# A change to a kernel

A Trainium2 kernel in Tile for eight cores. Each change is traced through the code before it is run; then its result is given, and at the end why.

## The inputs

From the reference program:

~~~python
kernel_name = 'mk_adaln_d1_jaxref_r8_784c1a'
~~~

The reference program's inputs, by name, type and shape, before any split over the cores:

~~~text
L0_attn_x: bfloat16 [4, 512, 128]
L0_attn_Wq: bfloat16 [128, 128]
L0_attn_Wk: bfloat16 [128, 128]
L0_attn_Wv: bfloat16 [128, 128]
L0_attn_Wg: bfloat16 [128, 128]
L0_attn_Wo: bfloat16 [128, 128]
L0_attn_gn_w: bfloat16 [128]
L0_attn_gn_b: bfloat16 [128]
L0_ffn_W1: bfloat16 [8, 128, 256]
L0_ffn_b1: bfloat16 [8, 256]
L0_ffn_W3: bfloat16 [8, 128, 256]
L0_ffn_b3: bfloat16 [8, 256]
L0_ffn_W2: bfloat16 [8, 256, 128]
L0_ffn_b2: bfloat16 [8, 128]
L0_ffn_Wg: bfloat16 [128, 8]
L0_ffn_bg: bfloat16 [8]
L0_ffn_Wf: bfloat16 [128, 128]
L0_ffn_bf: bfloat16 [128]
L0_c: bfloat16 [4, 128]
L0_wmod: bfloat16 [128, 768]
~~~

## The kernel

This version passes the check below.

~~~python
import numpy as np
import ml_dtypes
from concourse import bass, mybir
from concourse.libnrt import PhysicalAddress, get_dma_mask_from_physical, logical_to_physical_core_id
F32 = mybir.dt.float32
BF16 = mybir.dt.bfloat16
ALU = mybir.AluOpType
ACTF = mybir.ActivationFunctionType
PSUM = bass.MemoryType.PSUM
_BD = ("core_a", "core_b")
def input_shard_spec():
    return {
        "L0_attn_x": (_BD, None, None),
        "L0_c": (_BD, None),
    }
def _tables():
    bf = ml_dtypes.bfloat16
    P = np.arange(128)
    head = P // 8
    d = P % 8
    ident = np.eye(128)
    perm = np.zeros((128, 128))
    for h in range(16):
        for i in range(4):
            perm[h * 8 + i + 4, h * 8 + i] = -1.0
            perm[h * 8 + i, h * 8 + i + 4] = 1.0
    same = (head[:, None] == head[None, :]).astype(np.float64)
    b8 = same / 8.0
    cent = ident - b8
    mean = np.full((128, 128), 1.0 / 128.0)
    causal = (P[:, None] % 32 <= np.arange(32)[None, :]).astype(np.float64)
    smask = (((P % 32) // 8)[:, None] == np.arange(4)[None, :]).astype(np.float64)
    con1 = np.concatenate([ident, perm, cent], axis=1)
    con2 = np.concatenate(
        [np.repeat(smask, 32, axis=1), ident - mean, mean, b8] + [causal] * 8 + [same, same], axis=1
    )
    inv = 1.0 / 10000.0 ** (np.arange(0, 8, 2) / 8.0)
    f = inv[d % 4]
    gam = 1.0 - 2.0 ** (-5.0 - head)
    lg = np.log(gam)
    def tab(t, sign, scale):
        ang = t[None, :] * f[:, None]
        w = np.exp(sign * t[None, :] * lg[:, None]) * scale
        return np.stack([np.cos(ang) * w, np.sin(ang) * w], axis=1)
    t = np.arange(256, dtype=np.float64)
    q = tab(t, 1.0, 8 ** -0.5)
    k = tab(t, -1.0, 1.0)
    rope = np.stack([k, q], axis=1).reshape(128, 1024)
    dyn = np.zeros((2, 128, 768))
    dyn[0, :, 0:128] = ident
    dyn[1, :, 128:256] = ident
    pk = tab(t - 256.0, -1.0, 1.0)
    dyn[1, :, 256:] = pk.transpose(2, 1, 0).reshape(128, 512)
    return con1.astype(bf), con2.astype(bf), rope.astype(bf), dyn.reshape(256, 768).astype(bf)
def kernel(tc, ins, outs):
    nc = tc.nc
    con1_np, con2_np, rope_np, dyn_np = _tables()
    con1_d = nc.inline_tensor(con1_np, name="kcon1")
    con2_d = nc.inline_tensor(con2_np, name="kcon2")
    rope_d = nc.inline_tensor(rope_np, name="krope")
    dyn_d = nc.inline_tensor(dyn_np, name="kdyn")
    with tc.tile_pool(name="wp", bufs=1) as wp, tc.tile_pool(name="pp", bufs=1, space=PSUM) as pp:
        def sb(shape, dt, name, tag=None, bufs=None):
            if tag is None:
                return wp.tile(shape, dt, name=name)
            return wp.tile(shape, dt, name=name, tag=tag, bufs=bufs)
        def bank(i, name, shape=(128, 512)):
            return pp.tile(list(shape), F32, name=name, tag="bank%d" % i)
        V, S, G, T = nc.vector, nc.scalar, nc.gpsimd, nc.tensor
        mm = T.matmul
        with tc.manual_schedule():
            x = sb([128, 2, 2, 128], BF16, "x")
            cT = sb([128, 1], BF16, "cT")
            con1 = sb([128, 384], BF16, "con1")
            wmod = sb([128, 768], BF16, "wmod")
            wk = sb([128, 128], BF16, "wk")
            wq = sb([128, 128], BF16, "wq")
            dyn = sb([128, 768], BF16, "dyn")
            rope = sb([128, 2, 2, 256], BF16, "rope")
            wv = sb([128, 128], BF16, "wv")
            wg = sb([128, 128], BF16, "wg")
            con2 = sb([128, 1024], BF16, "con2")
            ld = nc.sync.dma_start
            ld(out=x[:], in_=ins["L0_attn_x"][0].rearrange("(k p j) d -> p k j d", k=2, j=2))
            ld(out=cT[:], in_=ins["L0_c"].rearrange("o d -> d o"))
            ld(out=con1[:], in_=con1_d[:, :])
            ld(out=wv[:], in_=ins["L0_attn_Wv"][:, :])
            ld(out=rope[:].rearrange("p a b c -> p (a b c)"), in_=rope_d[:, :])
            ld(out=con2[:], in_=con2_d[:, :])
            half = S.partition_id() % 2
            S.dma_start(out=dyn[:], in_=dyn_d[bass.ds(half * 128, 128), :])
            S.preload_act_table_set("natural_log_exp_and_others")
            G.dma_start(out=wmod[:], in_=ins["L0_wmod"][:, :])
            G.dma_start(out=wk[:], in_=ins["L0_attn_Wk"][:, :])
            G.dma_start(out=wg[:], in_=ins["L0_attn_Wg"][:, :])
            G.dma_start(out=wq[:], in_=ins["L0_attn_Wq"][:, :])
            ident, perm, cent = con1[:, 0:128], con1[:, 128:256], con1[:, 256:384]
            sel = [dyn[:, 0:128], dyn[:, 128:256]]
            smask = con2[:, 0:128].rearrange("p (s j) -> p s j", s=4)
            cen2, mean2, b8 = con2[:, 128:256], con2[:, 256:384], con2[:, 384:512]
            emask = con2[:, 512:1024]
            same = con2[:, 768:896]
            wo = sb([128, 128], BF16, "wo")
            gnw = sb([128, 1], BF16, "gnw")
            gnb = sb([128, 1], BF16, "gnb")
            fg = sb([128, 8], BF16, "fg")
            b1 = sb([128, 8, 2], BF16, "b1")
            b3 = sb([8, 256], BF16, "b3")
            bgz = sb([128, 8], BF16, "bgz")
            bf = sb([1, 128], BF16, "bf")
            bfz = sb([128, 128], BF16, "bfz")
            b2 = sb([8, 128], BF16, "b2")
            w1 = sb([128, 8, 256], BF16, "w1")
            w3 = sb([128, 8, 256], BF16, "w3")
            w2 = sb([128, 8, 2, 128], BF16, "w2")
            wf = sb([128, 128], BF16, "wf")
            epsc = sb([128, 1], F32, "epsc")
            onec = sb([128, 1], F32, "onec")
            ones = sb([128, 256], BF16, "ones")
            vblk = sb([128, 8, 4, 4, 8], BF16, "vblk")
            V.memset(ones[:], 1.0)
            V.memset(epsc[:], 1e-5)
            V.memset(onec[:], 1.0)
            V.memset(bgz[:], 0.0)
            V.memset(bfz[:], 0.0)
            V.memset(vblk[:], 0.0)
            near = sb([128, 3, 256], BF16, "near")
            far = sb([128, 4, 256], BF16, "far")
            V.memset(near[:], 0.0)
            V.memset(far[:], 0.0)
            b3z = sb([128, 256], BF16, "b3z")
            b1z = sb([128, 256], BF16, "b1z")
            b1r = sb([2, 256], BF16, "b1r")
            G.memset(b1z[:], 0.0)
            sbz = sb([128, 15], BF16, "sbz")
            G.memset(b3z[:], 0.0)
            G.memset(sbz[:], 0.0)
            ld(out=wo[:], in_=ins["L0_attn_Wo"][:, :])
            ld(out=gnb[:], in_=ins["L0_attn_gn_b"].rearrange("(d o) -> d o", o=1))
            ld(out=gnw[:], in_=ins["L0_attn_gn_w"].rearrange("(d o) -> d o", o=1))
            ld(out=wf[:], in_=ins["L0_ffn_Wf"][:, :])
            ld(out=w3[:], in_=ins["L0_ffn_W3"].rearrange("e d h -> d e h"))
            ld(out=w1[:], in_=ins["L0_ffn_W1"].rearrange("e d h -> d e h"))
            ld(out=b3[:], in_=ins["L0_ffn_b3"][:, :])
            ld(out=b1r[:], in_=ins["L0_ffn_b1"][0:2, :])
            ld(out=b1[:], in_=ins["L0_ffn_b1"].rearrange("e (p b) -> p e b", b=2))
            ld(out=fg[:], in_=ins["L0_ffn_Wg"][:, :])
            ld(out=bgz[0:1, :], in_=ins["L0_ffn_bg"].rearrange("(o e) -> o e", o=1))
            ld(out=bf[:], in_=ins["L0_ffn_bf"].rearrange("(o d) -> o d", o=1))
            ld(out=w2[:], in_=ins["L0_ffn_W2"].rearrange("e (p b) o -> p e b o", b=2))
            ld(out=b2[:], in_=ins["L0_ffn_b2"][:, :])
            dum = [bank(2, "dum")]
            def keep_warm(n):
                for _ in range(n):
                    mm(dum[0][:, 0:256], ones[:, 0:128], ones[:], start=True, stop=True, skip_group_check=True)
            keep_warm(14)
            cc = sb([128, 1], F32, "cc")
            ce = sb([128, 3], F32, "ce")
            scf = sb([128, 1], F32, "scf")
            sc = sb([128, 2], BF16, "sc")
            st = sb([128, 4, 6], F32, "st")
            mv = sb([128, 4, 2], F32, "mv")
            x4 = x[:].rearrange("p k j d -> p (k j) d")
            V.tensor_scalar(cc[:], cT[:], -80.0, None, ALU.max)
            S.activation(ce[:, 0:1], cc[:], ACTF.Exp, scale=-1.0)
            lnv = sb([128, 4], F32, "lnv")
            rs = sb([128, 4], F32, "rs")
            def rstd(k):
                S.activation(lnv[:, k::2], mv[:, k::2, 1], ACTF.Ln, bias=epsc[:])
                return lambda: S.activation(rs[:, k::2], lnv[:, k::2], ACTF.Exp, scale=-0.5)
            xn = sb([128, 2, 2, 128], BF16, "xn")
            xn4 = xn[:].rearrange("p k j d -> p (k j) d")
            def norm(t):
                V.tensor_scalar(
                    xn4[:, t, :], x4[:, t, :], mv[:, t, 0:1], rs[:, t:t + 1], ALU.subtract, ALU.mult
                )
            V.bn_stats(st[:, 0, :], x4[:, 0, :])
            V.bn_stats(st[:, 2, :], x4[:, 2, :])
            V.bn_aggr(mv[:, 0, :], st[:, 0, :])
            V.bn_aggr(mv[:, 2, :], st[:, 2, :])
            S.activation(ce[:, 1:2], ce[:, 0:1], ACTF.Ln, bias=onec[:])
            exp02 = rstd(0)
            S.activation(ce[:, 2:3], ce[:, 1:2], ACTF.Exp, scale=-1.0)
            exp02()
            V.bn_stats(st[:, 1, :], x4[:, 1, :])
            V.bn_stats(st[:, 3, :], x4[:, 3, :])
            V.bn_aggr(mv[:, 1, :], st[:, 1, :])
            V.bn_aggr(mv[:, 3, :], st[:, 3, :])
            exp13 = rstd(1)
            exp13()
            V.tensor_tensor(sc[:, 0:1], cc[:], ce[:, 2:3], ALU.mult)
            V.tensor_tensor(scf[:], cc[:], ce[:, 2:3], ALU.mult)
            norm(0)
            norm(2)
            V.tensor_tensor(sc[:, 1:2], scf[:], sc[:, 0:1], ALU.subtract)
            norm(1)
            norm(3)
            pw1 = bank(1, "pw1")
            mm(pw1[:, 0:256], wk[:], con1[:, 0:256], start=True, stop=True)
            keep_warm(2)
            kqT = sb([128, 2, 2, 128], BF16, "kqT")
            pmod = bank(0, "pmod")
            for i, j in enumerate((0, 1, 3, 4)):
                mm(pmod[:, i:i + 1], wmod[:, j * 128:(j + 1) * 128], sc[:, 0:1], start=True, stop=(j not in (1, 4)))
                if j in (1, 4):
                    mm(pmod[:, i:i + 1], ident, ones[:, 0:1], start=False, stop=True)
            mod = sb([128, 4], F32, "mod")
            S.copy(mod[:], pmod[:, 0:4])
            pw2 = bank(7, "pw2")
            keep_warm(2)
            vgT = sb([128, 2, 128], BF16, "vgT")
            S.copy(kqT[:, 0].rearrange("p r d -> p (r d)"), pw1[:, 0:256])
            gabs = sb([128, 129], F32, "gabs")
            gsgn = sb([128, 129], F32, "gsgn")
            gr = sb([128, 129], F32, "gr")
            pxt = [bank(3, "pxt0"), bank(5, "pxt1")]
            pxp = bank(6, "pxp")
            hm = sb([128, 256], BF16, "hm")
            hp = sb([128, 2, 128], BF16, "hp")
            for j in range(2):
                for k in range(2):
                    mm(pxt[j][:, 0:128], xn[:, k, j, :], sel[k], start=(k == 0), stop=(k == 1))
            for j in range(2):
                mm(pxp[:, 128 * j:128 + 128 * j], xn[:, 0, j, :], ident, start=True, stop=True)
            pmg = bank(4, "pmg")
            for k in range(2):
                mm(pmg[:, 0:1], wmod[:, 256:384], sc[:, k:k + 1], start=(k == 0), stop=(k == 1))
            for k in range(2):
                mm(
                    pmg[:, 1:129], sc[:, k:k + 1].to_broadcast([128, 128]), wmod[:, 640:768],
                    start=(k == 0), stop=(k == 1),
                )
            pw1q = bank(1, "pw1q")
            mm(pw1q[:, 0:256], wq[:], con1[:, 0:256], start=True, stop=True)
            mm(pw2[:, 0:128], wv[:], cent, start=True, stop=True)
            mm(pw2[:, 128:256], wg[:], ident, start=True, stop=True)
            S.activation(hm[:, 0::2], pxt[0][:, 0:128], ACTF.Identity, bias=mod[:, 0:1], scale=mod[:, 1:2])
            V.tensor_scalar(hm[:, 1::2], pxt[1][:, 0:128], mod[:, 1:2], mod[:, 0:1], ALU.mult, ALU.add)
            S.activation(gabs[:], pmg[:, 0:129], ACTF.Abs, scale=2.0)
            S.copy(kqT[:, 1].rearrange("p r d -> p (r d)"), pw1q[:, 0:256])
            S.copy(vgT[:].rearrange("p a d -> p (a d)"), pw2[:, 0:256])
            S.activation(
                hp[:].rearrange("p j k -> p (j k)"), pxp[:, 0:256], ACTF.Identity,
                bias=mod[:, 0:1], scale=mod[:, 1:2],
            )
            V.tensor_scalar(gsgn[:], pmg[:, 0:129], 0.0, 0.5, ALU.is_ge, ALU.subtract)
            V.scalar_tensor_tensor(gr[:], gabs[:], 0.5, gsgn[:], ALU.max, ALU.mult)
            keep_warm(2)
            G.tensor_copy(sbz[:, 7:8], mod[:, 2:3])
            xc = sb([128, 4, 128], BF16, "xc")
            for t in range(4):
                G.tensor_scalar(xc[:, t, :], x4[:, t, :], mv[:, t, 0:1], None, ALU.subtract)
            wog = sb([128, 128], BF16, "wog")
            G.tensor_scalar(wog[:], wo[:], gr[:, 0:1], None, ALU.mult)
            pk = bank(4, "pk")
            pq = bank(5, "pq")
            pgt = bank(3, "pgt")
            gcl = sb([128, 256], F32, "gcl")
            for r in range(2):
                mm(pk[:, r * 256:r * 256 + 256], kqT[:, 0, r, :], hm[:], start=True, stop=True)
            for r in range(2):
                mm(pq[:, r * 256:r * 256 + 256], kqT[:, 1, r, :], hm[:], start=True, stop=True)
            pvr = bank(1, "pvr")
            mm(pgt[:, 0:256], vgT[:, 1, :], hm[:], start=True, stop=True)
            graw = sb([128, 256], F32, "graw")
            S.copy(graw[:], pgt[:, 0:256])
            wvs = vgT[:, 0, :].rearrange("p (g s e) -> p g s e", g=4, s=4)
            for c in range(8):
                for s in range(4):
                    mm(
                        pvr[32 * s:32 * s + 32, 32 * c:32 * c + 32], hm[:, 32 * c:32 * c + 32], wvs[:, :, s, :],
                        start=True, stop=True,
                    )
            pkp = bank(6, "pkp")
            for j in range(2):
                mm(
                    pkp[:, j * 256:j * 256 + 256], hp[:, j, :], kqT[:, 0].rearrange("p r d -> p (r d)"),
                    start=True, stop=True,
                )
            pv = bank(7, "pv")
            for j in range(2):
                mm(pv[:, 256 + j * 128:384 + j * 128], hp[:, j, :], vgT[:, 0, :], start=True, stop=True)
            for t in range(2):
                mm(pv[:, t * 128:t * 128 + 128], hm[:, t * 128:t * 128 + 128], vgT[:, 0, :], start=True, stop=True)
            keep_warm(3)
            km = sb([128, 2, 256], BF16, "km")
            kr = sb([128, 256], BF16, "kr")
            kz = sb([128, 8, 4, 32], BF16, "kz")
            qm = sb([128, 2, 256], BF16, "qm")
            qr = sb([128, 256], BF16, "qr")
            V.tensor_tensor(km[:].rearrange("p a b -> p (a b)"), pk[:], rope[:, 0].rearrange("p a b -> p (a b)"), ALU.mult)
            V.tensor_tensor(qm[:].rearrange("p a b -> p (a b)"), pq[:], rope[:, 1].rearrange("p a b -> p (a b)"), ALU.mult)
            V.tensor_tensor(kr[:], km[:, 0, :], km[:, 1, :], ALU.add)
            G.tensor_tensor(qr[:], qm[:, 0, :], qm[:, 1, :], ALU.add)
            V.tensor_tensor(
                kz[:],
                kr[:].rearrange("p (c j) -> p c j", c=8).unsqueeze(2).to_broadcast([128, 8, 4, 32]),
                smask.unsqueeze(1).to_broadcast([128, 8, 4, 32]),
                ALU.mult,
            )
            kp = sb([128, 2, 2, 128], BF16, "kp")
            V.tensor_tensor(kp[:].rearrange("p j r d -> p (j r d)"), pkp[:], dyn[:, 256:768], ALU.mult)
            vt = sb([128, 4, 128], BF16, "vt")
            sg = sb([128, 256], F32, "sg")
            kt = sb([128, 2, 128], BF16, "kt")
            def vcopy(s):
                r = slice(32 * s, 32 * s + 32)
                S.copy(vblk[r, :, :, s, :], pvr[r, 0:256].rearrange("p (c g e) -> p c g e", c=8, g=4))
            vcopy(0)
            vcopy(1)
            S.copy(vt[:].rearrange("p t d -> p (t d)"), pv[:])
            pkt = pp.tile([128, 2, 128], BF16, name="pkt", tag="bank0")
            for t in range(2):
                T.transpose(pkt[:, t, :], kr[:, t * 128:(t + 1) * 128], ident)
            S.copy(kt[:], pkt[:])
            vcopy(2)
            vcopy(3)
            gate = sb([128, 256], F32, "gate")
            gnbf = sb([128, 1], F32, "gnbf")
            gbz = sb([128, 256], BF16, "gbz")
            b1f = sb([128, 8, 2], F32, "b1f")
            G.tensor_copy(gnbf[:], gnb[:])
            G.tensor_scalar(gcl[:], graw[:], -80.0, None, ALU.max)
            psc = [bank(i, "psc%d" % g) for g, i in enumerate((3, 4, 5, 7))]
            for c in range(8):
                for g in range(4):
                    r = slice(32 * g, 32 * g + 32)
                    cs = slice(32 * c, 32 * c + 32)
                    mm(psc[g][:, cs], kz[r, c].rearrange("p s j -> p (s j)"), qr[r, cs], start=True, stop=True)
            for t in range(2):
                for g in range(4):
                    r = slice(32 * g, 32 * g + 32)
                    if t == 1 and g == 3:
                        continue
                    mm(psc[g][:, 256 + t * 128:384 + t * 128], kt[r, t, :], vt[r, t, :], start=True, stop=True)
            pst = bank(0, "pst")
            n = 0
            for j in range(2):
                for r in range(2):
                    mm(pst[:, 0:128], kp[:, j, r, :], vt[:, 2 + j, :], start=(n == 0), stop=(n == 3))
                    n += 1
            pwo = bank(1, "pwo")
            mm(pwo[:, 0:128], wog[:], ident, start=True, stop=True)
            mm(pwo[:, 128:256], wog[:], cen2, start=True, stop=True)
            woL = sb([128, 2, 128], BF16, "woL")
            keep_warm(3)
            at = sb([128, 4, 512], BF16, "at")
            sts = sb([128, 128], BF16, "sts")
            ats3 = sb([128, 384], BF16, "ats3")
            ats2 = sb([128, 512], BF16, "ats2")
            V.tensor_tensor(at[:, 0, :], psc[0][:], emask, ALU.mult)
            S.copy(ats3[:], psc[3][:, 0:384])
            G.tensor_tensor(at[:, 3, 0:384], ats3[:], emask[:, 0:384], ALU.mult)
            S.copy(ats2[:], psc[2][:])
            S.activation(sg[:], gcl[:], ACTF.Exp, scale=-1.0)
            S.activation(sg[:], sg[:], ACTF.Ln, bias=onec[:])
            S.activation(sg[:], sg[:], ACTF.Exp, scale=-1.0)
            V.tensor_tensor(at[:, 1, :], psc[1][:], emask, ALU.mult)
            V.tensor_tensor(at[:, 2, :], ats2[:], emask, ALU.mult)
            V.tensor_tensor(sts[:], pst[:, 0:128], same, ALU.mult)
            V.tensor_tensor(gate[:], gcl[:], sg[:], ALU.mult)
            wfg = sb([128, 128], BF16, "wfg")
            G.tensor_tensor(wfg[:], wf[:], gr[:, 1:129], ALU.mult)
            G.tensor_tensor(bfz[0:1, :], bf[:], gr[0:1, 1:129], ALU.mult)
            G.tensor_scalar(gbz[:], gate[:], gnbf[:], None, ALU.mult)
            pob = bank(6, "po")
            po = pob[:, 0:256]
            for n, gs in enumerate(((0,), (1, 3), (2,))):
                for g in gs:
                    for t in range(2):
                        lo = t * 128 + g * 32 + 32
                        if lo < 256:
                            mm(
                                po[:, lo:256], at[:, g, 256 + t * 128:384 + t * 128], qr[:, lo:256],
                                start=(n == 0 and t == 0), stop=False, skip_group_check=True,
                            )
                if n == 2:
                    mm(po, sts[:], qr[:], start=False, stop=False, skip_group_check=True)
                for g in gs:
                    r = slice(32 * g, 32 * g + 32)
                    for c in range(8):
                        cs = slice(32 * c, 32 * c + 32)
                        mm(
                            po[r, cs], vblk[:, c, g].rearrange("p s e -> p (s e)"), at[:, g, cs],
                            start=False, stop=(n == 2), skip_group_check=True,
                        )
            sq = sb([128, 256], BF16, "sq")
            S.activation(sq[:], po, ACTF.Square)
            S.copy(woL[:].rearrange("p a d -> p (a d)"), pwo[:, 0:256])
            az = sb([128, 256], BF16, "az")
            V.scalar_tensor_tensor(az[:], po, gnw[:], gate[:], ALU.mult, ALU.mult)
            w1v = w1[:].rearrange("p e (h b) -> p e b h", b=2)
            w3v = w3[:].rearrange("p e (h b) -> p e b h", b=2)
            pb = bank(4, "pb")
            def shift3(e):
                mm(
                    pb[0:8, 0:256], sbz[:, 7 - e:15 - e], w3[:, e, :],
                    start=(e == 0), stop=(e == 7), skip_group_check=True,
                )
            for e in range(3):
                shift3(e)
            pfb = bank(7, "pf")
            pf = pfb[:, 0:256].rearrange("p (j d) -> p j d", j=2)
            for j in range(2):
                for k in range(2):
                    mm(pf[:, j, :], sel[k], x[:, k, j, :], start=(j == 0 and k == 0), stop=False, skip_group_check=True)
                mm(pf[:, j, :], ones[:, 0:128], bfz[:], start=False, stop=False, skip_group_check=True)
            pvar = bank(0, "pvar")
            mm(pvar[:, 0:256], b8, sq[:], start=True, stop=True)
            pwf = bank(5, "pwf")
            w2T = sb([128, 4, 128], BF16, "w2T")
            w2g = sb([128, 2, 2, 128], BF16, "w2g")
            for i in range(4):
                mm(pwf[:, i * 128:i * 128 + 128], w2[:, 6 + i // 2, i % 2, :], ident, start=True, stop=True)
            for e in range(3, 8):
                shift3(e)
            lv = sb([128, 256], F32, "lv")
            rz = sb([128, 256], BF16, "rz")
            S.activation(lv[:], pvar[:, 0:256], ACTF.Ln, bias=epsc[:])
            S.activation(rz[:], lv[:], ACTF.Exp, scale=-0.5)
            z = sb([128, 256], BF16, "z")
            V.tensor_tensor(z[:], az[:], rz[:], ALU.mult)
            V.tensor_tensor(b3z[0:8, :], pb[0:8, 0:256], b3[:], ALU.add)
            pxc = bank(1, "pxc")
            xcv = pxc[:, 0:256].rearrange("d (p j) -> d j p", j=2)
            for j in range(2):
                for k in range(2):
                    mm(
                        xcv[:, j, :], xc[:, 2 * k + j, :], sel[k],
                        start=(j == 0 and k == 0), stop=False, skip_group_check=True,
                    )
            mm(pxc[:, 0:256], woL[:, 1, :], gbz[:], start=False, stop=False, skip_group_check=True)
            S.copy(w2T[:].rearrange("p i h -> p (i h)"), pwf[:])
            mm(pxc[:, 0:256], woL[:, 1, :], z[:], start=False, stop=True, skip_group_check=True)
            pwg = bank(5, "pwg")
            for i in range(4):
                mm(pwg[:, i * 128:i * 128 + 128], w2T[:, i, :], wfg[:], start=True, stop=True)
            for j in range(2):
                mm(pf[:, j, :], gbz[:, j::2], woL[:, 0, :], start=False, stop=False, skip_group_check=True)
                mm(pf[:, j, :], z[:, j::2], woL[:, 0, :], start=False, stop=False, skip_group_check=True)
            sq2 = sb([128, 256], BF16, "sq2")
            S.activation(sq2[:], pxc[:, 0:256], ACTF.Square)
            ax = sb([128, 256], BF16, "ax")
            V.tensor_scalar(ax[:], pxc[:, 0:256], mod[:, 3:4], None, ALU.mult)
            V.tensor_copy(w2g[:].rearrange("p e b d -> p (e b d)"), pwg[:])
            pv2 = bank(6, "pv2")
            mm(pv2[:, 0:256], mean2, sq2[:], start=True, stop=True)
            b1v = b1z[:].rearrange("p (h b) -> p b h", b=2)
            b3v = b3z[:].rearrange("p (h b) -> p b h", b=2)
            p1s, p3s, h3s, us, hss = {}, {}, {}, {}, {}
            def bias3(e):
                p3 = p3s[e] = bank(3 + 2 * (e % 2), "p3")
                for b in range(2):
                    mm(
                        p3[:, b * 256:b * 256 + 256], b3v[:, b, :], ident[:, e:e + 1].to_broadcast([128, 256]),
                        start=(b == 0), stop=False, skip_group_check=True,
                    )
            def bias1(e):
                p1 = p1s[e] = bank(4 + 2 * (e % 2), "p1")
                for b in range(2):
                    mm(
                        p1[:, b * 256:b * 256 + 256], b1v[:, b, :], ident[:, e:e + 1].to_broadcast([128, 256]),
                        start=(b == 0), stop=False, skip_group_check=True,
                    )
            bias3(0)
            pb2 = bank(2, "pb2")
            for e in range(2):
                mm(
                    pb2[0:2, 0:256], sbz[:, 7 - e:9 - e], w1[:, e, :],
                    start=(e == 0), stop=False, skip_group_check=True,
                )
            for e in range(2, 8):
                for b in range(2):
                    i = 256 + 2 * e + b
                    mm(
                        pb2[:, i:i + 1], w1v[:, e, b, :], sbz[:, 7:8],
                        start=False, stop=True, skip_group_check=True,
                    )
            l2 = sb([128, 256], F32, "l2")
            r2 = sb([128, 256], BF16, "r2")
            S.activation(l2[:], pv2[:, 0:256], ACTF.Ln, bias=epsc[:])
            S.activation(r2[:], l2[:], ACTF.Exp, scale=-0.5)
            S.preload_act_table_set("silu_and_others")
            h2 = sb([128, 256], BF16, "h2")
            V.tensor_tensor(h2[:], ax[:], r2[:], ALU.mult)
            bias3(1)
            V.tensor_tensor(
                b1f[:, 2:8].rearrange("p e b -> p (e b)"), pb2[:, 260:272],
                b1[:, 2:8].rearrange("p e b -> p (e b)"), ALU.add,
            )
            V.tensor_tensor(b1z[0:2, :], pb2[0:2, 0:256], b1r[:], ALU.add)
            pmx = bank(0, "pmx")
            def up3(e):
                for b in range(2):
                    mm(
                        p3s[e][:, b * 256:b * 256 + 256], w3v[:, e, b, :], h2[:],
                        start=False, stop=(b == 1), skip_group_check=True,
                    )
            def up1(e):
                pre = e < 2
                if not pre:
                    p1s[e] = bank(4 + 2 * (e % 2), "p1")
                for b in range(2):
                    mm(
                        p1s[e][:, b * 256:b * 256 + 256], w1v[:, e, b, :], h2[:],
                        start=not pre, stop=True, skip_group_check=True,
                    )
            def h3copy(e, eng=None):
                h3 = h3s[e] = sb([128, 2, 256], BF16, "h3", tag="h3", bufs=3)
                (eng or S.copy)(h3[:].rearrange("p b k -> p (b k)"), p3s[e][:])
            def umul(e, bs=(0, 1)):
                if 0 in bs:
                    us[e] = sb([128, 2, 256], BF16, "u", tag="u", bufs=3)
                if e < 2:
                    V.tensor_tensor(
                        us[e][:].rearrange("p b k -> p (b k)"), p1s[e][:], h3s[e][:].rearrange("p b k -> p (b k)"),
                        ALU.mult,
                    )
                    return
                for b in bs:
                    sl = slice(b * 256, b * 256 + 256)
                    V.scalar_tensor_tensor(
                        us[e][:, b, :], p1s[e][:, sl], b1f[:, e, b:b + 1], h3s[e][:, b, :], ALU.add, ALU.mult
                    )
            def act(e, bs=None):
                if bs is None or bs == 0:
                    hss[e] = sb([128, 2, 256], BF16, "hs", tag="hs", bufs=3)
                if bs is None:
                    S.activation(hss[e][:], us[e][:], ACTF.Silu)
                else:
                    S.activation(hss[e][:, bs, :], us[e][:, bs, :], ACTF.Silu)
            ess, pes = {}, {}
            def down(e):
                if e % 2 == 0:
                    pes[e // 2] = bank(1 + (e // 2) % 2, "pe")
                pe = pes[e // 2][:].rearrange("p (e j d) -> p e j d", e=2, j=2)
                for j in range(2):
                    for b in range(2):
                        mm(pe[:, e % 2, j, :], hss[e][:, b, j::2], w2[:, e, b, :], start=(b == 0), stop=(b == 1))
            def evac(i, eng, part=None):
                if not part:
                    ess[i] = sb([128, 2, 2, 128], BF16, "es", tag="es", bufs=3)
                o = ess[i][:].rearrange("p e j d -> p (e j d)")
                sl = slice(0, 512) if part is None else slice(part * 256, part * 256 + 256)
                eng(o[:, sl], pes[i][:, sl])
            dgs = {}
            def diag(i):
                dg = dgs[i] = sb([128, 2, 2, 128], BF16, "dg", tag="dg", bufs=3)
                for j in range(2):
                    G.tensor_tensor(
                        dg[:, :, j, :],
                        wgt[:, j, 2 * i:2 * i + 2].unsqueeze(2).to_broadcast([128, 2, 128]),
                        ident.unsqueeze(1).to_broadcast([128, 2, 128]),
                        ALU.mult,
                    )
            def mix(i):
                for e in range(2):
                    for j in range(2):
                        mm(
                            pmx[:, j * 128:j * 128 + 128], ess[i][:, e, j, :], dgs[i][:, e, j, :],
                            start=False, stop=(i == 2 and e == 1), skip_group_check=True,
                        )
            hws = {}
            def scale(e, b, eng):
                if b == 0:
                    hws[e] = sb([128, 2, 256], BF16, "hw%d" % e)
                eng.tensor_tensor(hws[e][:, b, :], hss[e][:, b, :], wb[:, e - 6, :], ALU.mult)
            def last(e, bs=(0, 1)):
                for b in bs:
                    for j in range(2):
                        mm(
                            pf[:, j, :], hws[e][:, b, j::2], w2g[:, e - 6, b, :],
                            start=False, stop=(e == 7 and b == 1), skip_group_check=True,
                        )
            mx = sb([128, 2, 8], F32, "mx")
            dl = sb([128, 2, 8], F32, "dl")
            keep = sb([128, 2, 8], F32, "keep")
            th = sb([128, 2, 8], F32, "th")
            den = sb([128, 2, 8], F32, "den")
            ee = sb([128, 2, 8], F32, "ee")
            ssum = sb([128, 2], F32, "ssum")
            wgt = sb([128, 2, 8], BF16, "wgt")
            wT = sb([8, 256], BF16, "wT")
            pwt = pmx[0:8, 0:256]
            wb = sb([128, 2, 256], BF16, "wb")
            pwb = [
                bk[:, 256:512].rearrange("h (p j) -> h j p", j=2) for bk in (pmx, pfb)
            ]
            up3(0)
            up3(1)
            bias1(0)
            up1(0)
            bias1(1)
            up1(1)
            plb = bank(2, "pl")
            pl = plb[:, 0:16].rearrange("p (j e) -> p j e", j=2)
            for j in range(2):
                mm(pl[:, j, :], h2[:, j::2], fg[:], start=(j == 0), stop=False, skip_group_check=True)
                mm(
                    pl[:, j, :], sbz[:, 7:8].to_broadcast([128, 128]), fg[:],
                    start=False, stop=False, skip_group_check=True,
                )
                mm(pl[:, j, :], ones[:, 0:128], bgz[:], start=False, stop=True, skip_group_check=True)
            h3copy(0, V.tensor_copy)
            h3copy(1)
            umul(0)
            bias3(2)
            up3(2)
            umul(1)
            up1(2)
            act(0)
            bias3(3)
            up3(3)
            for j in range(2):
                V.max(mx[:, j, :], pl[:, j, :])
            V.tensor_tensor(dl[:], pl, mx[:, :, 0:1].to_broadcast([128, 2, 8]), ALU.subtract)
            V.tensor_tensor(keep[:], pl, mx[:, :, 1:2].to_broadcast([128, 2, 8]), ALU.is_ge)
            h3copy(2)
            S.activation(th[:], dl[:], ACTF.Tanh, scale=0.5)
            G.tensor_scalar(den[:], th[:], -1.0, 1.0, ALU.mult, ALU.add)
            G.tensor_scalar(th[:], th[:], 1.0, None, ALU.add)
            act(1)
            down(0)
            up1(3)
            umul(2, (0,))
            V.reciprocal(den[:], den[:])
            umul(2, (1,))
            G.tensor_tensor(ee[:], th[:], den[:], ALU.mult)
            G.tensor_tensor(keep[:], ee[:], keep[:], ALU.mult)
            bias3(4)
            up3(4)
            h3copy(3)
            act(2)
            down(1)
            up1(4)
            umul(3, (0,))
            V.reduce_sum(ssum[:], ee[:], axis=mybir.AxisListType.X)
            umul(3, (1,))
            V.reciprocal(ssum[:], ssum[:])
            for j in range(2):
                G.tensor_scalar(wgt[:, j, :], keep[:, j, :], ssum[:, j:j + 1], None, ALU.mult)
            evac(0, V.tensor_copy)
            for i in range(3):
                diag(i)
            bias3(5)
            up3(5)
            h3copy(4)
            act(3)
            down(2)
            up1(5)
            umul(4)
            for j in range(2):
                mm(pwt[:, j * 128:j * 128 + 128], wgt[:, j, :], ident, start=(j == 0), stop=True, skip_group_check=True)
            for e in range(2):
                for j in range(2):
                    mm(
                        pwb[e][:, j, :], wgt[:, j, 6 + e:7 + e].to_broadcast([128, 128]), ident,
                        start=False, stop=True, skip_group_check=True,
                    )
            bias3(6)
            up3(6)
            h3copy(5)
            act(4)
            down(3)
            up1(6)
            umul(5)
            S.copy(wb[:, 1, :], pfb[:, 256:512])
            evac(1, V.tensor_copy)
            bias3(7)
            up3(7)
            h3copy(6)
            S.copy(wT[:], pwt)
            act(5)
            down(4)
            up1(7)
            umul(6)
            S.copy(wb[:, 0, :], pmx[:, 256:512])
            h3copy(7)
            evac(2, V.tensor_copy, 0)
            act(6)
            down(5)
            umul(7)
            mm(pmx[:, 0:256], b2[:], wT[:], start=True, stop=False, skip_group_check=True)
            mix(0)
            mix(1)
            evac(2, V.tensor_copy, 1)
            scale(6, 0, G)
            act(7, 0)
            act(7, 1)
            mix(2)
            scale(6, 1, V)
            scale(7, 0, V)
            scale(7, 1, V)
            mxs = sb([128, 256], BF16, "mxs")
            yo = sb([128, 256], BF16, "yo")
            S.copy(mxs[:], pmx[:, 0:256])
            last(6)
            last(7, (0,))
            for j in range(2):
                mm(pf[:, j, :], mxs[:, j * 128:j * 128 + 128], wfg[:], start=False, stop=False, skip_group_check=True)
            last(7, (1,))
            S.copy(yo[:], pfb[:, 0:256])
        ov = outs[0].rearrange("b (h p j) d -> p (b h) (j d)", h=2, j=2)
        nc.sync.dma_start(out=ov[:, 0, :], in_=yo[:])
        with tc.collective(replica_groups=[list(range(8))], shared_outs=[near[:], far[:]], sems=2) as cc_:
            def route(arm, rank):
                phys = [
                    logical_to_physical_core_id(arm.logical - arm.logical % 8 + r, arm.node_id_4, trn_type="TRN2")
                    for r in (rank, 0)
                ]
                return phys[1], get_dma_mask_from_physical(*phys)
            for arm in tc.SwitchCoreId([mybir.EngineType.Pool], n=256):
                rank = arm.logical % 8
                if rank == 0:
                    cc_.wait_entry_barrier(synchronizes=[near[:], far[:]])
                    for sem, dst, ranks in ((0, near, range(1, 4)), (1, far, range(4, 8))):
                        total = sum(route(arm, r)[1].bit_count() for r in ranks)
                        cc_.wait_inc(cc_.sems[sem], total, acquire=[dst[:]])
                else:
                    phys, mask = route(arm, rank)
                    pa = PhysicalAddress.from_phys(phys)
                    dst, slot, sem = (near, rank - 1, 0) if rank < 4 else (far, rank - 4, 1)
                    cc_.remote_dma(
                        dst[:, slot, :], yo[:], remote_sem=cc_.sems[sem], pid=pa.pnc, routing_id=pa.rid,
                        dma_engine_mask=mask,
                    )
        nc.sync.dma_start(out=ov[:, 1:4, :], in_=near[:])
        nc.scalar.dma_start(out=ov[:, 4:8, :], in_=far[:])
~~~

## The check

Each version is built for the chip and then run in the instruction-level simulator with its race detector on. The run must end, and the outputs must be finite and agree with the reference within bounds. A version can fail by a data race, a semaphore race, a deadlock, NaN or inf, wrong values, a read of memory that it has not written, or a refusal by the build. The simulator fills memory that was never written with NaN and refuses most reads of bytes that still belong to an earlier tile. Tile gives a tile its slot at its first write; tiles of one tag take their slots in the order in which the code first writes them, while other ready work may be reordered; a deadlock over slots is found when the kernel is built.

## Change 1, to the kernel above

~~~diff
--- before.py
+++ after.py
@@ -207,9 +207,7 @@
             mod = sb([128, 4], F32, "mod")
             S.copy(mod[:], pmod[:, 0:4])
             pw2 = bank(7, "pw2")
-            keep_warm(2)
             vgT = sb([128, 2, 128], BF16, "vgT")
-            S.copy(kqT[:, 0].rearrange("p r d -> p (r d)"), pw1[:, 0:256])
             gabs = sb([128, 129], F32, "gabs")
             gsgn = sb([128, 129], F32, "gsgn")
             gr = sb([128, 129], F32, "gr")
@@ -222,7 +220,7 @@
                     mm(pxt[j][:, 0:128], xn[:, k, j, :], sel[k], start=(k == 0), stop=(k == 1))
             for j in range(2):
                 mm(pxp[:, 128 * j:128 + 128 * j], xn[:, 0, j, :], ident, start=True, stop=True)
-            pmg = bank(4, "pmg")
+            pmg = bank(0, "pmg")
             for k in range(2):
                 mm(pmg[:, 0:1], wmod[:, 256:384], sc[:, k:k + 1], start=(k == 0), stop=(k == 1))
             for k in range(2):
@@ -235,6 +233,7 @@
             mm(pw2[:, 0:128], wv[:], cent, start=True, stop=True)
             mm(pw2[:, 128:256], wg[:], ident, start=True, stop=True)
             S.activation(hm[:, 0::2], pxt[0][:, 0:128], ACTF.Identity, bias=mod[:, 0:1], scale=mod[:, 1:2])
+            S.copy(kqT[:, 0].rearrange("p r d -> p (r d)"), pw1[:, 0:256])
             V.tensor_scalar(hm[:, 1::2], pxt[1][:, 0:128], mod[:, 1:2], mod[:, 0:1], ALU.mult, ALU.add)
             S.activation(gabs[:], pmg[:, 0:129], ACTF.Abs, scale=2.0)
             S.copy(kqT[:, 1].rearrange("p r d -> p (r d)"), pw1q[:, 0:256])
@@ -282,7 +281,7 @@
                 mm(pv[:, 256 + j * 128:384 + j * 128], hp[:, j, :], vgT[:, 0, :], start=True, stop=True)
             for t in range(2):
                 mm(pv[:, t * 128:t * 128 + 128], hm[:, t * 128:t * 128 + 128], vgT[:, 0, :], start=True, stop=True)
-            keep_warm(3)
+            keep_warm(2)
             km = sb([128, 2, 256], BF16, "km")
             kr = sb([128, 256], BF16, "kr")
             kz = sb([128, 8, 4, 32], BF16, "kz")
@@ -321,6 +320,16 @@
             b1f = sb([128, 8, 2], F32, "b1f")
             G.tensor_copy(gnbf[:], gnb[:])
             G.tensor_scalar(gcl[:], graw[:], -80.0, None, ALU.max)
+            w1v = w1[:].rearrange("p e (h b) -> p e b h", b=2)
+            w3v = w3[:].rearrange("p e (h b) -> p e b h", b=2)
+            pb = bank(2, "pb")
+            def shift3(e):
+                mm(
+                    pb[0:8, 0:256], sbz[:, 7 - e:15 - e], w3[:, e, :],
+                    start=(e == 0), stop=(e == 7), skip_group_check=True,
+                )
+            shift3(0)
+            shift3(1)
             psc = [bank(i, "psc%d" % g) for g, i in enumerate((3, 4, 5, 7))]
             for c in range(8):
                 for g in range(4):
@@ -343,7 +352,8 @@
             mm(pwo[:, 0:128], wog[:], ident, start=True, stop=True)
             mm(pwo[:, 128:256], wog[:], cen2, start=True, stop=True)
             woL = sb([128, 2, 128], BF16, "woL")
-            keep_warm(3)
+            for e in range(2, 5):
+                shift3(e)
             at = sb([128, 4, 512], BF16, "at")
             sts = sb([128, 128], BF16, "sts")
             ats3 = sb([128, 384], BF16, "ats3")
@@ -389,15 +399,7 @@
             S.copy(woL[:].rearrange("p a d -> p (a d)"), pwo[:, 0:256])
             az = sb([128, 256], BF16, "az")
             V.scalar_tensor_tensor(az[:], po, gnw[:], gate[:], ALU.mult, ALU.mult)
-            w1v = w1[:].rearrange("p e (h b) -> p e b h", b=2)
-            w3v = w3[:].rearrange("p e (h b) -> p e b h", b=2)
-            pb = bank(4, "pb")
-            def shift3(e):
-                mm(
-                    pb[0:8, 0:256], sbz[:, 7 - e:15 - e], w3[:, e, :],
-                    start=(e == 0), stop=(e == 7), skip_group_check=True,
-                )
-            for e in range(3):
+            for e in range(5, 8):
                 shift3(e)
             pfb = bank(7, "pf")
             pf = pfb[:, 0:256].rearrange("p (j d) -> p j d", j=2)
@@ -412,15 +414,19 @@
             w2g = sb([128, 2, 2, 128], BF16, "w2g")
             for i in range(4):
                 mm(pwf[:, i * 128:i * 128 + 128], w2[:, 6 + i // 2, i % 2, :], ident, start=True, stop=True)
-            for e in range(3, 8):
-                shift3(e)
+            for e in range(2):
+                mm(
+                    pb[0:2, 256:512], sbz[:, 7 - e:9 - e], w1[:, e, :],
+                    start=False, stop=(e == 1), skip_group_check=True,
+                )
             lv = sb([128, 256], F32, "lv")
             rz = sb([128, 256], BF16, "rz")
             S.activation(lv[:], pvar[:, 0:256], ACTF.Ln, bias=epsc[:])
             S.activation(rz[:], lv[:], ACTF.Exp, scale=-0.5)
+            V.tensor_tensor(b3z[0:8, :], pb[0:8, 0:256], b3[:], ALU.add)
+            V.tensor_tensor(b1z[0:2, :], pb[0:2, 256:512], b1r[:], ALU.add)
             z = sb([128, 256], BF16, "z")
             V.tensor_tensor(z[:], az[:], rz[:], ALU.mult)
-            V.tensor_tensor(b3z[0:8, :], pb[0:8, 0:256], b3[:], ALU.add)
             pxc = bank(1, "pxc")
             xcv = pxc[:, 0:256].rearrange("d (p j) -> d j p", j=2)
             for j in range(2):
@@ -463,17 +469,12 @@
                         start=(b == 0), stop=False, skip_group_check=True,
                     )
             bias3(0)
-            pb2 = bank(2, "pb2")
-            for e in range(2):
-                mm(
-                    pb2[0:2, 0:256], sbz[:, 7 - e:9 - e], w1[:, e, :],
-                    start=(e == 0), stop=False, skip_group_check=True,
-                )
+            bias1(0)
             for e in range(2, 8):
                 for b in range(2):
-                    i = 256 + 2 * e + b
+                    i = 252 + 2 * e + b
                     mm(
-                        pb2[:, i:i + 1], w1v[:, e, b, :], sbz[:, 7:8],
+                        pxc[:, i:i + 1], w1v[:, e, b, :], sbz[:, 7:8],
                         start=False, stop=True, skip_group_check=True,
                     )
             l2 = sb([128, 256], F32, "l2")
@@ -484,11 +485,11 @@
             h2 = sb([128, 256], BF16, "h2")
             V.tensor_tensor(h2[:], ax[:], r2[:], ALU.mult)
             bias3(1)
+            bias1(1)
             V.tensor_tensor(
-                b1f[:, 2:8].rearrange("p e b -> p (e b)"), pb2[:, 260:272],
+                b1f[:, 2:8].rearrange("p e b -> p (e b)"), pxc[:, 256:268],
                 b1[:, 2:8].rearrange("p e b -> p (e b)"), ALU.add,
             )
-            V.tensor_tensor(b1z[0:2, :], pb2[0:2, 0:256], b1r[:], ALU.add)
             pmx = bank(0, "pmx")
             def up3(e):
                 for b in range(2):
@@ -587,10 +588,8 @@
                 bk[:, 256:512].rearrange("h (p j) -> h j p", j=2) for bk in (pmx, pfb)
             ]
             up3(0)
+            up1(0)
             up3(1)
-            bias1(0)
-            up1(0)
-            bias1(1)
             up1(1)
             plb = bank(2, "pl")
             pl = plb[:, 0:16].rearrange("p (j e) -> p j e", j=2)
~~~

### Trace

1. The diff in order.
 - One `keep_warm(2)` goes, and the copy of `pw1` to `kqT[:, 0]` leaves its place.
 - `pmg` moves from bank 4 to bank 0.
 - The `kqT[:, 0]` copy returns after the ScalarE `hm` activation, below the first write of `pw1q` (bank 1, the bank of `pw1`).
 - `keep_warm(3)` becomes `keep_warm(2)`.
 - `w1v`, `w3v`, `pb` and `shift3` move up; `pb` goes to bank 2; `shift3(0)` and `shift3(1)` precede the `psc` matmuls.
 - `keep_warm(3)` becomes `shift3` 2..4; later places hold 5..7.
 - Two `w1` matmuls write `pb[0:2, 256:512]` with `start=False`; `b3z` and `b1z` are formed before `z`.
 - `pb2` goes. `bias1(0)` follows `bias3(0)`, and 12 single-column matmuls write `pxc[:, 256:268]`.
 - `bias1(1)` follows `bias3(1)`; `b1f` reads `pxc`; the old `b1z` add goes; `up1(0)` and `up3(1)` swap.

2. Bank 1 at the moved copy. `mm(pw1q[:, 0:256], wq[:], ...)` is now written above `S.copy(kqT[:, 0]..., pw1[:, 0:256])`. Can `pw1q` overwrite `pw1` before the copy reads it? The release of `pw1` depends on all its accessors, the late copy included, so the first write of `pw1q` must wait for that copy.

3. Does that wait close a cycle? TensorE order is `pw1`, `pmod`, `pxt`, `pxp`, `pmg`, `pw1q`, `pw2`. ScalarE order is `mod` copy, `hm[:, 0::2]`, `kqT[:, 0]`, `gabs`, `kqT[:, 1]`. The copy waits for `pw1` and for its place behind `hm`. `hm` needs `pxt[0]` and `mod`, and both come from matmuls ahead of `pw1q`. `pmg` needs only the `mod` copy to free bank 0. ScalarE can therefore reach the copy while TensorE stands at `pw1q`, and no cycle forms among the engine queues. A builder that placed instructions strictly in global source order would stall here; the inner working of `manual_schedule` is not printed. The other reuses of bank tags in the kernel have the last read above the next first write, so this is the one inversion. Ready work on another engine may go ahead of a blocked first write, which suffices here.

4. Bank 0 with `pmg`. The sequence is `pmod`, `pmg`, `pkt`, `pst`, `pvar`, `pmx`. `S.copy(mod[:], pmod[:, 0:4])` is the last read of `pmod` and stands above. `pmg` is last read by `gabs` and `gsgn`, above the transposes into `pkt`. Within `pmg`, the second group's `start` clears bits after column 0 has both its products; data stay. This bank's order is consistent.

5. Bank 2. Does a `keep_warm` still write `dum` after `pb` takes the slot? Remaining calls are 14, 2, 2 and 2, the last above `km`. `shift3(0)` is below it, so `dum` is finished. After `pb` come `pl` and `pe` of pair 1. The last read of `pb` is the `b1z` add, above `pl`.

6. `shift3` operands. `sbz` has 15 columns, with `mod[:, 2:3]` in column 7. Trip 0 takes 7:15, trip 3 takes 4:12, trip 7 takes 0:8; column 7 lands at row e each time. The GpSimd copy into `sbz` is above the first call, and so is the load of `w3`. `start` occurs only at e=0, and the calls run 0,1 then 2,3,4 then 5,6,7: eight in all. Matmuls between them go to other banks.

7. The `w1` pair in `pb`, columns 256:512, without `start`. Are the bits clear there? The Trainium skill's PSUM page says `first_mm` clears the whole 2 KiB bank on the quadrants written; `shift3(0)` writes 8 rows, hence quadrant 0, and rows 0:2 lie in it. Later `shift3` calls set only columns 0:256. At e=0 `sbz[:, 7:9]` puts `mod` at row 0 and zero at row 1, overwriting; at e=1 `sbz[:, 6:8]` adds into row 1 and zero into row 0. The values equal those of `pb2` before.

8. The adds on VectorE. `b3z` and `b1z` read `pb` after all ten matmuls in source order, so Tile orders them by bank. Each has one PSUM input and one SBUF input from partition 0. `b1r`, `b3` and the GpSimd memsets of `b1z` and `b3z` are far above. `bias1(0)` now reads `b1z` after this write. Nothing stands unwritten.

9. `pxc` columns 256:268. Index `252 + 2 * e + b`: e=2 gives 256 and 257, e=4 gives 260 and 261, e=7 gives 266 and 267. `b1f` reads `pxc[:, 256:268]`, 12 values matching `b1[:, 2:8]` in (e, b) order. Bits: the first `xcv` matmul has `start=True` on 128 partitions, clearing all four quadrants of bank 1; the remaining writes touch columns 0:256. So each single column overwrites.

10. Does TensorE write `pxc` while `sq2` or `ax` reads it? Both reads are above the 12 matmuls, and Tile serializes any same-bank pair of two engines within a tensor. TensorE waits for `ax`, which needs earlier `pxc` matmuls and `mod`. `b1f` is the last read, above `down(0)`, the next user of bank 1.

11. Earlier `bias1`. Bank 4 now runs `pk`, `psc[1]`, `p1`; `psc[1]` is last read by `at[:, 1, :]`, above. Bank 6 for `bias1(1)` follows `pv2`, last read by `l2`, also above; `l2` needs only `pv2`, which precedes on TensorE. `up1(0)` and `up1(1)` use `start=not pre`, False, and add onto the bias. The b=1 half of `bias1` overwrites clear bits since b=0 cleared the bank. `up1(2)` reclaims bank 4 after `umul(0)`.

12. The swap of `up3(1)` and `up1(0)` touches different banks, 5 and 4, both already biased, so it changes timing alone.

13. Weighing. Bits, indices, bank orders and operands agree with the old sums. The riskiest new access is the late read of `pw1` below the first write of `pw1q`; `S.activation(hm[:, 0::2], pxt[0]...)` stands ahead of it on ScalarE and its inputs all precede `pw1q`, so the wait can be met. The residual risk is a slot deadlock at build time if source order is followed across engines. The forecast is a pass.

Verdict before the run: it passes the check (chance of passing: 72 in 100).

### Result

The version passed the check.

## Why change 1 passed

A near version read memory that it had not written, or went out of bounds:

~~~text
concourse.bass_interp.WorkerFailure: Worker process crashed during simulation: 1 (exit code 1), 2 (exit code 1), 3 (exit code 1), 4 (exit code 1), 5 (exit code 1), 6 (exit code 1), 7 (exit code 1), 8 (exit code 1)
Worker 1 raised RuntimeError: Attempt to read data for psum tensor pmx_573 (id: 35) accessed memory that's potentially conflicting with
- pvar_498 (line 68, id: 26)
(The other workers' errors are in this exception's `raised`, and on stderr.)
~~~

From that version to this one:

~~~diff
--- before.py
+++ after.py
@@ -475,5 +475,5 @@
                     i = 252 + 2 * e + b
                     mm(
-                        pvar[:, i:i + 1], w1v[:, e, b, :], sbz[:, 7:8],
+                        pxc[:, i:i + 1], w1v[:, e, b, :], sbz[:, 7:8],
                         start=False, stop=True, skip_group_check=True,
                     )
@@ -488,5 +488,5 @@
             bias1(1)
             V.tensor_tensor(
-                b1f[:, 2:8].rearrange("p e b -> p (e b)"), pvar[:, 256:268],
+                b1f[:, 2:8].rearrange("p e b -> p (e b)"), pxc[:, 256:268],
                 b1[:, 2:8].rearrange("p e b -> p (e b)"), ALU.add,
             )
~~~

The easiest place to break is where the 12 single-column matmuls park their results. In this version the bank they use is handed to a tile that clears its `has_written` bits before accumulating.

The near version put them in `pvar[:, 256:268]`, bank 0, whose next tile is `pmx`. The first write there, `mm(pwt[:, j * 128:...], ..., start=(j == 0), ...)`, covers 8 rows, so it clears quadrant 0 only. The `pwb[0]` matmuls then write `pmx[:, 256:512]` on 128 partitions with `start=False`. In quadrants 1 to 3, columns 256 to 267 still carry the bits set through `pvar`, so those matmuls add onto `pvar`'s bytes. The message names the pair, `pmx` reading against `pvar`; that the reader is a `pwb[0]` matmul is likely, as no instruction is named.

In this version those columns of bank 0 stay clear: `mm(pvar[:, 0:256], b8, sq[:], start=True, stop=True)` clears the whole bank on all four quadrants and sets bits only in columns 0 to 255. `pwb[0]` overwrites. The columns now sit in `pxc`, bank 1, whose next tile `pe` starts each group with `start=(b == 0)` on 128 partitions.

The deciding rule, that a start clears one bank times the quadrants written, is on the Trainium skill's PSUM page.

On a chip. No chip run of this version is shown, and a pass in the simulator leaves that open.

The trace in hindsight. The forecast was right. Step 9 came nearest to deciding it: the bits of `pxc` are clear when the 12 columns are written. It looked only at bits coming in. Step 10 names `down(0)` as the next user of bank 1 but does not test whether its `start=(b == 0)` clears what the columns leave set; step 4 checks bank 0 by read order and by the bits within `pmg`, not the `start=False` writes of `pwb[0]`.

Step 3 left open how the builder treats the `pw1`/`pw1q` inversion, since the inner working of `manual_schedule` is not printed; the pass settles that it builds and ends in the simulator.

To carry over. When spare columns of a PSUM bank take extra matmul results, check the bank's next tile too: before a later `start=False` write to those columns, have a start clear their bits on each quadrant it writes, or a VectorE memset set them to 0.0.
